# A change to a kernel

A Trainium2 kernel in raw Bass. Each change is traced through the code before it is run; then its result is given, and at the end why.

## The inputs

From the reference program:

~~~python
kernel_name = 'mk_recurrent_d1_jaxref_r4_53a5fc'
~~~

The reference program's inputs, by name, type and shape:

~~~text
L0_attn_x: float32 [1, 2048, 512]
L0_attn_Wq: float32 [512, 2048]
L0_attn_Wk: float32 [512, 2048]
L0_attn_Wv: float32 [512, 2048]
L0_attn_Wz: float32 [512, 2048]
L0_attn_Wa: float32 [512, 16]
L0_attn_Wb: float32 [512, 16]
L0_attn_conv_q_w: float32 [2048, 4]
L0_attn_conv_k_w: float32 [2048, 4]
L0_attn_conv_v_w: float32 [2048, 4]
L0_attn_norm_w: float32 [2048]
L0_attn_Wout: float32 [2048, 512]
L0_ffn_up_weight: float32 [2048, 512]
L0_ffn_down_weight: float32 [512, 2048]
L0_ffn_up_scale: float32 [2048]
L0_ffn_down_scale: float32 [512]
L0_ffn_output_scale: float32 [1]
~~~

## The kernel

This version passes the check below. Parts that the changes do not touch are left out, as marked.

~~~python
import concourse.bass as bass
from concourse import mybir
from contextlib import ExitStack
def gated_recurrent_block_kernel(
    nc: bass.Bass,
    x: bass.AP,
    wq: bass.AP,
    wk: bass.AP,
    wv: bass.AP,
    wz: bass.AP,
    wa: bass.AP,
    wb: bass.AP,
    conv_q: bass.AP,
    conv_k: bass.AP,
    conv_v: bass.AP,
    norm_w: bass.AP,
    wout: bass.AP,
    up_t: bass.AP,
    down_t: bass.AP,
    up_scale: bass.AP,
    down_scale: bass.AP,
    output_scale: bass.AP,
    masks: bass.AP,
    rope_cos: bass.AP,
    rope_sin: bass.AP,
    out: bass.AP,
):
# ... lines 28 to 31 left out
    P = 128
    S, HID = x.shape
    KT = HID // P
    HD = wq.shape[1]
    D = P
    H = HD // D
    FH = up_t.shape[1]
    FT = FH // P
    CH = 512
    G = S // CH
    BC = CH // P
    NB = S // P
    LAGS = 4
    HALO = LAGS - 1
    TAPS = 4
    BW = P + LAGS
    AB = 2 * H
    LN_EPS, RMS_EPS, NORM_FLOOR = 1e-5, 1e-6, 1e-24
    SCALE = float(D) ** -0.5
    C_ID, C_SEL, C_HALO, C_BAND, C_PER, C_WIN = 0, P, 2 * P, 3 * P, 3 * P + BW, 3 * P + BW + LAGS
    WIN = 2 * LAGS
    o_scratch = nc.dram_tensor("o_scratch", [HD, S], fp32).ap()
    rq_scratch = nc.dram_tensor("rq_scratch", [G, P + LAGS, BC], fp32).ap()
    def wait(eng, sem, count):
        if isinstance(count, int) and count <= 0:
            return
        eng.wait_ge(sem, count)
    top = ExitStack()
    with top:
        def sb(name, shape, dt=fp32, at=top):
            return at.enter_context(nc.sbuf_tensor(name, shape, dt))
        def sem(name, at=top):
            return at.enter_context(nc.semaphore(name))
        const = sb("const", [P, masks.shape[1]])
        neg_half = sb("neg_half", [P, 2 * NB])
        gap_x = sb("gap_x", [P, 16])
        x_hi = sb("x_hi", [P, KT, S], f32r)
        x_lo = sb("x_lo", [P, KT, S], f32r)
        sq_sum = sb("sq_sum", [P, S])
# ... lines 71 to 73 left out
        nw_sb = sb("nw_sb", [P, H])
# ... lines 75 to 88 left out
        def sum_squares(bank, blocks):
            for b in blocks:
                last = nc.tensor.matmul(bank[:, 2 * b:2 * b + 2], sq_sum[:, b * P:(b + 1) * P],
                                        ones[:, :], start=True, stop=True)
            return last
        ident = const[:, C_ID:C_ID + P]
        sel_own = const[:, C_SEL:C_SEL + P]
        sel_next = const[:, C_HALO:C_HALO + P]
        band = const[:, C_BAND:C_BAND + BW]
        period = const[:, C_PER:C_PER + LAGS]
# ... lines 99 to 105 stand in the diff
            gate0 = sb("gate0", [P, NB, H * LAGS], at=att)
            raw = {n: sb(f"raw_{n}", [P, KT, D], at=att) for n in "qkvz"}
            gap_w = sb("gap_w", [P, 24], at=att)
            w_hi = {n: sb(f"whi_{n}", [P, KT, D], f32r, at=att) for n in "qkvz"}
            w_lo = {n: sb(f"wlo_{n}", [P, KT, D], f32r, at=att) for n in "qkvz"}
            w_dram = {"q": wq, "k": wk, "v": wv, "z": wz}
            raw_in = {n: sem(f"raw_in_{n}", att) for n in "qkvz"}
            whi_done = {n: sem(f"whi_done_{n}", att) for n in "qkvz"}
            wlo_done = {n: sem(f"wlo_done_{n}", att) for n in "qkvz"}
            def w_slice(n, h):
                return w_dram[n].rearrange("(t p) n -> p t n", p=P)[:, :, bass.ds(h * D, D)]
            attention(nc, locals())
        ffn_and_output(nc, locals())
def attention(nc, env):
    (fp32, f32r, ALU, ACT, P, S, HID, KT, H, D, CH, G, BC, NB, LAGS, HALO, TAPS, BW, AB, SCALE, LN_EPS,
     NORM_FLOOR, WIN, sb, sem, wait) = (
# ... lines 122 to 132 stand in the diff
    NC = H * G
    HALF = D // 2
    with ExitStack() as ctx:
        cos = sb("cos", [P, S], at=ctx)
        sin = sb("sin", [P, S], at=ctx)
        y = {n: sb(f"y_{n}", [P, 2, CH], at=ctx) for n in "qkv"}
        rot = {"k": sb("rot_k", [P, S], at=ctx)}
        v_tok = sb("v_tok", [P, NB, D], at=ctx)
        coef = sb("coef", [P, 2, BC, BW], at=ctx)
        rot["q"] = sb("rot_q", [P, S + LAGS], at=ctx)
        u = {n: sb(f"u_{n}", [P, 2, CH + HALO], at=ctx) for n in "qkv"}
        swapped = {n: sb(f"swapped_{n}", [P, 2, CH], at=ctx) for n in "qk"}
# ... lines 145 to 147 left out
        rq_own = sb("rq_own", [P, LAGS, BC], at=ctx)
        gate_k = sb("gate_k", [P, G, BC, LAGS], at=ctx)
        gates = sb("gates", [P, BC, LAGS], at=ctx)
        z_act = sb("z_act", [P, 2, CH], at=ctx)
        out_sq = sb("out_sq", [P, CH], at=ctx)
# ... lines 153 to 159 stand in the diff
        homes = (flat(up_raw[:, :, :, :], 4), flat(down_raw[:, :, :, :], 4), flat(v_tok[:, :, :], 3),
                 rot["k"][:, :])
        xt = [home.rearrange("p (b d) -> p b d", b=BC) for home in homes]
        spare = flat(coef[:, :, :, :], 4)
        stats = spare[:, 0:6 * NB].rearrange("p (b n) -> p b n", b=NB)
# ... lines 165 to 167 left out
        by_act = [b for b in range(NB) if b >= AHEAD and (b - AHEAD) % 2 == 0]
        unused = y["v"]
        ab_raw, ab_hi, ab_lo = raw["z"], w_hi["z"], w_lo["z"]
        ab_t = rot["q"][0:AB, 0:S]
        ab = out_sq[:, :].rearrange("p (b n) -> p b n", b=NB)
# ... lines 173 to 180 stand in the diff
        small_in = sem("small_in", ctx)
        ab_zeroed = sem("ab_zeroed", ctx)
        root_set = sem("root_set", ctx)
        ab_in = sem("ab_in", ctx)
        stats_done = sem("stats_done", ctx)
# ... lines 186 to 203 left out
        prod_done = sem("prod_done", ctx)
        tanh_done = sem("tanh_done", ctx)
        gate_done = sem("gate_done", ctx)
        tables_in = sem("tables_in", ctx)
        cleared = sem("cleared", ctx)
# ... lines 209 to 223 left out
        rq_in = sem("rq_in", ctx)
        rq_masked = sem("rq_masked", ctx)
        rq_joined = sem("rq_joined", ctx)
        scores_done = sem("scores_done", ctx)
        gates_done = sem("gates_done", ctx)
# ... lines 229 to 234 stand in the diff
        sq_asked = sem("sq_asked", ctx)
        sq_added = sem("sq_added", ctx)
        block = ctx.enter_context(nc.Block())
        def back(h, g, k):
            h2, g2 = (h, g - k) if g >= k else (h - 1, g - k + G)
            if isinstance(h2, int) and not 0 <= h2 < H:
                return None
            return h2, g2
# ... lines 243 to 253 left out
        def is_start(h, g):
            return isinstance(h, int) and h == 0 and g == 0
        def is_tail(h, g, step):
            return isinstance(h, int) and h == H and g == step
        def is_last(h):
            return isinstance(h, int) and h >= H - 1
        def cols(g):
            return slice(g * CH, (g + 1) * CH)
        @block.sync
        def _(sp):
# ... lines 264 to 266 left out
            for b in range(BC):
                sp.dma_start(xt[0][:, b, :], x_view[:, b, :]).then_inc(x_in[b], 16)
                if b == 0:
                    sp.dma_start(const[:, :], env["masks"]).then_inc(const_in, 16)
# ... lines 271 to 274 left out
            for n in "qk":
                sp.dma_start(raw[n][:, :, :], w_slice(n, 0)).then_inc(raw_in[n], 16)
            load_x(2)
            load_x(3)
            sp.dma_start(raw["v"][:, :, :], w_slice("v", 0)).then_inc(raw_in["v"], 16)
            for n in "qkv":
                sp.dma_start(cw[n][:, :], env[f"conv_{n}"]).then_inc(small_in, 16)
            sp.dma_start(nw_sb[:, :], env["norm_w"]).then_inc(small_in, 16)
# ... lines 283 to 286 left out
            sp.dma_start(raw["z"][:, :, :], w_slice("z", 0)).then_inc(raw_in["z"], 16)
            wait(sp, turned_x, 2 * BC)
            def load_weights(n, h):
                wait(sp, wlo_done[n], h)
                sp.dma_start(raw[n][:, :, :], w_slice(n, h)).then_inc(raw_in[n], 16)
            def step(h, g):
# ... lines 293 to 299 left out
                if at := back(h, g, 1):
# ... lines 301 to 304 left out
                    sp.dma_start(rq_scratch[g1, P:P + LAGS, 0:BC - 1], own[0:LAGS, 1:BC]).then_inc(rq_stored, 16)
                    first = own[0:LAGS, 0:1] if g1 > 0 else rot["q"][0:LAGS, S:S + 1]
                    sp.dma_start(rq_scratch[(g1 - 1) % G, P:P + LAGS, BC - 1:BC], first,
# ... lines 308 to 315 left out
                if at := back(h, g, 2):
                    g2 = at[1]
                    wait(sp, rq_stored, 48 * (c if back(h, g, 1) else c - 1))
                    runs = bass.AP(tensor=rq_scratch.tensor, offset=rq_scratch[g2].offset,
                                   ap=[[LAGS * BC, P // LAGS], [0, LAGS], [1, WIN * BC]])
                    sp.dma_start(rq_win[:, g2 % 2, :, :].rearrange("p j b -> p (j b)"), runs).then_inc(rq_in, 16)
                if at := back(h, g, 3):
                    h3, g3 = at
                    wait(sp, o_done, c - 2)
                    sp.dma_start(o_scratch[bass.ds(h3 * D, D), cols(g3)], o_buf[:, g3 % 2, :]
# ... lines 326 to 332 stand in the diff
            def root_of_variance(b):
                before = len([i for i in by_act if i < b])
                if b in by_act:
                    pool.wait_ge(squares_summed, before + 1)
                    nc.gpsimd.tensor_scalar(rstd[:, b:b + 1], mean_var[:, b, 1:2], 1.0 / HID, LN_EPS,
                                            ALU.mult, ALU.add).then_inc(var_eps, 1)
                else:
                    pool.wait_ge(moments, b + 1 - before)
                    nc.gpsimd.tensor_scalar(rstd[:, b:b + 1], mean_var[:, b, 1:2], LN_EPS, None, ALU.add
                                            ).then_inc(var_eps, 1)
                pool.wait_ge(var_eps, b + 1)
                nc.gpsimd.tensor_tensor(rstd[:, b:b + 1], rstd[:, b:b + 1], neg_half[:, b:b + 1], ALU.pow
                                        ).then_inc(rstd_done, 1)
            def mean_from_sum(i):
                mean = mean_var[:, by_act[i], 0:1]
                pool.wait_ge(x_summed, i + 1)
                nc.gpsimd.tensor_scalar(mean, mean, -1.0 / HID, None, ALU.mult).then_inc(minus_mean, 1)
            nc.gpsimd.memset(neg_half[:, :], -0.5).then_inc(root_set, 1)
            nc.gpsimd.memset(ab_raw[:, :, :], 0.0).then_inc(ab_zeroed, 1)
            pool.wait_ge(root_set, 1)
            for b in range(BC):
                root_of_variance(b)
            mean_from_sum(0)
            nc.gpsimd.memset(ones[:, :], 1.0).then_inc(ones_set, 1)
# ... lines 357 to 362 stand in the diff
                                        ALU.subtract).then_inc(wlo_done[n], 1)
            for b in range(BC, NB):
                if b + 2 in by_act and b > BC:
                    mean_from_sum(by_act.index(b + 2))
                root_of_variance(b)
                if b == 2 * BC - 1:
                    pool.wait_ge(abw_hi, 1)
                    nc.gpsimd.tensor_tensor(ab_lo[:, :, :], ab_raw[:, :, :], ab_hi[:, :, :].bitcast(fp32),
                                            ALU.subtract).then_inc(abw_lo, 1)
                if b in (BC + 1, 2 * BC + 1, 3 * BC + 1):
                    split_lo("qkv"[b // BC - 1], 0)
# ... lines 374 to 380 stand in the diff
                    h1, g1 = at
                    blocks = slice(g1 * BC, (g1 + 1) * BC)
                    wait(pool, norms_done, c)
                    pool.sem_inc(norms_seen, 1)
                    nc.gpsimd.tensor_scalar(norms[:, g1 % 2, :], norms[:, g1 % 2, :], NORM_FLOOR, None, ALU.max
# ... lines 386 to 388 left out
                    nc.gpsimd.tensor_tensor(rnorm[:, g1 % 2, :], norms[:, g1 % 2, :],
                                            neg_half[:, 0:2 * BC], ALU.pow).then_inc(root_done, 1)
                    wait(pool, root_done, c)
                    if is_start(h, g - 1):
                        pool.wait_ge(gate_done, 2)
                    nc.gpsimd.tensor_tensor(
                        gate_k[:, g1, :, :], gate0[:, blocks, bass.ds(h1 * LAGS, LAGS)],
                        rnorm[:, g1 % 2, BC:2 * BC][:, :, None].broadcast_to([P, BC, LAGS]),
                        ALU.mult).then_inc(rnorm_done, 1)
                if g == 1 and back(h, g, 0) and not (isinstance(h, int) and h == 0):
# ... lines 399 to 402 left out
                if at := back(h, g, 2):
# ... lines 404 to 406 left out
                    nc.gpsimd.tensor_tensor(win, win, window[:, :, None].broadcast_to([P, WIN, BC]), ALU.mult
                                            ).then_inc(rq_masked, 1)
                    wait(pool, rq_masked, c - 1)
                    nc.gpsimd.tensor_tensor(rq_own[:, :, :], win[:, 0:LAGS, :], win[:, LAGS:WIN, :], ALU.add
                                            ).then_inc(rq_joined, 1)
                    wait(pool, rq_joined, c - 1)
                    wait(pool, rnorm_done, c - 1)
# ... lines 414 to 424 stand in the diff
        def _(act):
            def ab_out(g):
                act.wait_ge(ab_proj, g + 1)
                nc.scalar.activation(ab_t[:, g * CH:(g + 1) * CH], ab_banks[g % 2][0:AB, :], ACT.Copy
                                     ).then_inc(abt_done, 1)
            def sum_x(i):
# ... lines 431 to 434 left out
                nc.scalar.activation(unused[:, 0, :], xt[b // BC][:, b % BC, :], ACT.Copy,
                                     accum_out=mean_var[:, b, 0:1]).then_inc(x_summed, 1)
            def sum_squares_of_x(i):
# ... lines 438 to 441 left out
                nc.scalar.activation(unused[:, 1, :], xt[b // BC][:, b % BC, :], ACT.Square,
                                     bias=mean_var[:, b, 0:1], accum_out=mean_var[:, b, 1:2]
                                     ).then_inc(squares_summed, 1)
            for b in range(NB):
                if b == BC:
                    act.wait_ge(ab_in, 32)
                    nc.scalar.activation(ab_hi[:, :, :], ab_raw[:, :, :], ACT.Copy).then_inc(abw_hi, 1)
                act.wait_ge(turned_x, b + 1)
                nc.scalar.activation(x_hi[:, :, b * P:(b + 1) * P],
                                     turn_banks[b % 4].rearrange("p (t n) -> p t n", t=KT),
                                     ACT.Copy).then_inc(hi_done, 1)
# ... lines 453 to 456 left out
                if b % 3 == 2 and b // 3 < 3:
                    n = "qkv"[b // 3]
                    act.wait_ge(raw_in[n], 16)
                    nc.scalar.activation(w_hi[n][:, :, :], raw[n][:, :, :], ACT.Copy).then_inc(whi_done[n], 1)
                if b == 2 * BC + 1:
                    ab_out(0)
# ... lines 463 to 469 stand in the diff
                nc.scalar.activation(w_hi[n][:, :, :], raw[n][:, :, :], ACT.Copy).then_inc(whi_done[n], 1)
            def silu_and_tap(n, bank, h, g, c):
                wait(act, proj_done[n], c + 1)
                wait(act, conv_done[n], 3 * (c - 1))
                nc.scalar.activation(u[n][:, g % 2, HALO:], bank[:, :], ACT.Silu).then_inc(silu_done[n], 1)
# ... lines 475 to 481 left out
                if g < G - 1:
                    nc.scalar.activation(u[n][:, (g + 1) % 2, 0:HALO], bank[:, CH - HALO:CH], ACT.Silu
                                         ).then_inc(silu_done[n], 1)
                else:
                    nc.scalar.activation(u[n][:, 0, 0:HALO], rot["q"][:, S:S + HALO], ACT.Copy
                                         ).then_inc(silu_done[n], 1)
                nc.scalar.activation(y[n][:, g % 2, :], u[n][:, g % 2, 0:CH], ACT.Copy,
                                     scale=cw[n][:, bass.ds(h * TAPS, 1)]).then_inc(tap_done[n], 1)
# ... lines 490 to 493 left out
            act.wait_ge(raw_in["z"], 16)
            nc.scalar.activation(w_hi["z"][:, :, :], raw["z"][:, :, :], ACT.Copy).then_inc(whi_done["z"], 1)
            def copy_v(g1, c):
                wait(act, turned_v, c)
                wait(act, out_done, c - 3)
# ... lines 499 to 508 stand in the diff
                if at := back(h, g, 1):
                    g1 = at[1]
                    wait(act, turned_qk, c)
                    wait(act, rnorm_done, c - 2)
                    for i, bank in enumerate((bank_tqv, bank_tk)):
                        for b in range(BC):
                            block_of = bank[:, b * P:(b + 1) * P]
                            last = nc.scalar.activation(block_of, block_of, ACT.Square,
                                                        accum_out=norms[:, g1 % 2, i * BC + b:i * BC + b + 1])
                    last.then_inc(norms_done, 1)
                if front and not is_start(h, g):
                    silu_and_tap("q", bank_qv, h, g, c)
                    silu_and_tap("k", bank_kz, h, g, c)
                if back(h, g, 1) and not front:
# ... lines 523 to 540 stand in the diff
                    wait(act, o_done, c - 3)
                    bank = bank_qv if is_tail(h, g, 1) else bank_kz
# ... lines 543 to 550 stand in the diff
        @block.vector
        def _(dve):
            def moments_of(b):
                i = b - len([a for a in by_act if a < b])
                if b < BC:
                    dve.wait_ge(x_in[b], 16)
# ... lines 557 to 561 left out
            def normalize(b):
                part = xt[b // BC][:, b % BC, :]
                dve.wait_ge(rstd_done, b + 1)
                nc.vector.tensor_scalar(part, part, mean_var[:, b, 0:1], rstd[:, b:b + 1],
                                        ALU.add if b in by_act else ALU.subtract, ALU.mult
                                        ).then_inc(normed, 1)
            def x_low(b):
                dve.wait_ge(hi_done, b + 1)
                nc.vector.tensor_tensor(
                    x_lo[:, :, b * P:(b + 1) * P], turn_banks[b % 4].rearrange("p (t n) -> p t n", t=KT),
                    x_hi[:, :, b * P:(b + 1) * P].bitcast(fp32), ALU.subtract).then_inc(lo_done, 1)
# ... lines 573 to 581 left out
                    x_low(b - 4)
            def conv_tap(n, i, h, g, c):
                if i == 1:
                    wait(dve, tap_done[n], c + 1)
                else:
                    wait(dve, conv_done[n], 3 * c + i - 1)
# ... lines 588 to 593 stand in the diff
                    wait(dve, conv_done[n], 3 * c + 3)
                    wait(dve, scores_done, c - 3)
                    op = nc.vector.tensor_tensor(to, y[n][:, g % 2, :], cos[:, cols(g)], ALU.mult)
                elif i == 1:
                    wait(dve, swap_in[n][g % 2], 32 * (c // 2 + 1) if isinstance(c, int) else
                         c * 16 + (32 if g % 2 == 0 else 16))
                    op = nc.vector.tensor_tensor(sw, sw, sin[:, cols(g)], ALU.mult)
                else:
                    wait(dve, rope_done[n], 3 * c + 2)
                    op = nc.vector.tensor_tensor(to, to, sw, ALU.add)
                op.then_inc(rope_done[n], 1)
            def step(h, g):
                c = h * G + g
                if back(h, g, 0):
# ... lines 608 to 610 left out
                if is_start(h, g):
                    dve.wait_ge(ab_turned, 1)
                    nc.vector.tensor_copy(ab, bank_ab.rearrange("p (b n) -> p b n", b=NB)).then_inc(ab_done, 1)
# ... lines 614 to 616 left out
                    for r in range(LAGS):
                        nc.vector.tensor_scalar(bx[:, 0:NB, :, r], ab[:, :, H:AB], period[:, r:r + 1], None, ALU.mult
                                                ).then_inc(bx_done, 1)
                if is_start(h, g - 1):
                    for i in range(2):
                        blocks = slice(i * HALF_NB, (i + 1) * HALF_NB)
                        dve.wait_ge(picked, i + 1)
                        nc.vector.tensor_tensor(
                            gate0[:, blocks, :].rearrange("p b (h r) -> p b h r", h=H),
                            pick_banks[i].rearrange("p (b h r) -> p b h r", b=HALF_NB, h=H),
                            ab[:, blocks, 0:H][:, :, :, None].broadcast_to([P, HALF_NB, H, LAGS]),
# ... lines 628 to 639 stand in the diff
                if is_start(h, g - 1):
                    for i in range(2):
                        part = gate0[:, i * HALF_NB:(i + 1) * HALF_NB, :]
                        dve.wait_ge(tanh_done, i + 1)
                        nc.vector.tensor_scalar(part, part, 1.0, 0.5 * SCALE, ALU.add, ALU.mult
                                                ).then_inc(gate_done, 1)
                at2, at3 = back(h, g, 2), back(h, g, 3)
                if at2:
                    h2, g2 = at2
                    w = coef[:, g2 % 2, :, :]
                    wait(dve, scores_done, c - 1)
                    wait(dve, out_done, c - 2)
                    wait(dve, gates_done, c - 1)
                    nc.vector.tensor_tensor(
                        w.rearrange("p b (a r) -> p b a r", r=LAGS),
                        scores.rearrange("p b (a r) -> p b a r", r=LAGS),
                        gates[:, :, None, :].broadcast_to([P, BC, BW // LAGS, LAGS]),
# ... lines 657 to 669 stand in the diff
                                            ).then_inc(coef_done, 1)
            schedule(dve, step)
        @block.tensor
        def _(pe):
            def turn_x(b):
                pe.wait_ge(normed, b + 1)
                wait(pe, lo_done, b - 3)
                for t in range(KT):
                    last = nc.tensor.transpose(turn_banks[b % 4][:, t * P:(t + 1) * P],
                                               xt[b // BC][:, b % BC, t * P:(t + 1) * P], ident)
                last.then_inc(turned_x, 1)
            TERMS = 3 * KT
            def project_ab(g, terms=range(TERMS)):
# ... lines 683 to 686 left out
                for i in terms:
                    w, part = ((ab_hi, x_hi), (ab_lo, x_hi), (ab_hi, x_lo))[i // KT]
                    last = nc.tensor.matmul(ab_banks[g % 2], w[:, i % KT, :], part[:, i % KT, cols(g)],
                                            start=(i == 0), stop=(i == TERMS - 1))
                if terms[-1] == TERMS - 1:
                    last.then_inc(ab_proj, 1)
            def project(n, bank, h, g, c, terms=range(TERMS)):
                if terms[0] == 0:
                    wait(pe, wlo_done[n], h + 1)
                for i in terms:
                    w, part = ((w_hi, x_hi), (w_lo, x_hi), (w_hi, x_lo))[i // KT]
                    last = nc.tensor.matmul(bank[:, :], w[n][:, i % KT, :], part[:, i % KT, cols(g)],
                                            start=(i == 0), stop=(i == TERMS - 1))
                if terms[-1] == TERMS - 1:
                    last.then_inc(proj_done[n], 1)
            pe.wait_ge(const_in, 16)
            def first_q(terms):
# ... lines 704 to 710 left out
                for i in terms:
                    w, part = ((w_hi, x_hi), (w_lo, x_hi), (w_hi, x_lo))[i // KT]
                    last = nc.tensor.matmul(bank_qv[:, :], w["q"][:, i % KT, :], part[:, i % KT, cols(0)],
                                            start=(i == 0), stop=(i == TERMS - 1))
                if terms[-1] == TERMS - 1:
                    last.then_inc(proj_done["q"], 1)
            early, late = range(TERMS // 2), range(TERMS // 2, TERMS)
            for b in range(NB):
# ... lines 719 to 722 left out
                    project_ab(0, early if b == BC + 3 else late)
                elif b in (BC + 5, BC + 6):
                    project("k", bank_kz, 0, 0, 0, early if b == BC + 5 else late)
                elif b in (BC + 7, BC + 8):
                    project_ab(1, early if b == BC + 7 else late)
# ... lines 728 to 734 stand in the diff
                for b in range(BC):
                    last = nc.tensor.transpose(bank_tqv[:, b * P:(b + 1) * P],
                                               y["v"][:, g1 % 2, b * P:(b + 1) * P], ident)
                last.then_inc(turned_v, 1)
            def sum_values(g3, c):
# ... lines 740 to 754 stand in the diff
                front = back(h, g, 0)
                at1, at2, at3 = (back(h, g, k) for k in (1, 2, 3))
                if at1:
                    g1 = at1[1]
                    wait(pe, v_tok_done, c - 1)
                    wait(pe, norms_done, c - 1)
                    for n, bank in (("q", bank_tqv), ("k", bank_tk)):
                        wait(pe, conv_done[n], 3 * c)
                        for b in range(BC):
                            last = nc.tensor.transpose(bank[:, b * P:(b + 1) * P],
                                                       y[n][:, g1 % 2, b * P:(b + 1) * P], ident)
                    last.then_inc(turned_qk, 1)
                if front and not is_start(h, g):
                    wait(pe, silu_done["v"], 2 * c)
                    project("q", bank_qv, h, g, c)
                if is_start(h, g - 1):
                    pe.wait_ge(bx_done, LAGS + 1)
                    for i in range(2):
                        own = bx[:, i * HALF_NB:(i + 1) * HALF_NB, :, :].rearrange("p b h r -> p (b h r)")
                        after = bx[:, i * HALF_NB + 1:(i + 1) * HALF_NB + 1, :, :].rearrange(
                            "p b h r -> p (b h r)")
                        nc.tensor.matmul(pick_banks[i], sel_own, own, start=True, stop=False)
                        nc.tensor.matmul(pick_banks[i], sel_next, after, start=False, stop=True
                                         ).then_inc(picked, 1)
                if front and not is_start(h, g):
                    wait(pe, z_done, c - 2)
                    project("k", bank_kz, h, g, c)
                if front:
                    wait(pe, silu_done["q"], 2 * c + 2)
                    project("v", bank_qv, h, g, c)
                if is_start(h, g):
                    pe.wait_ge(abt_done, G)
                    for b in range(NB):
                        last = nc.tensor.transpose(bank_ab[:, b * AB:(b + 1) * AB], ab_t[:, b * P:(b + 1) * P],
                                                   ident[0:AB, 0:AB])
                    last.then_inc(ab_turned, 1)
                if at2 and not is_tail(h, g, 1):
                    if front:
# ... lines 793 to 798 left out
                if at3 and front:
                    sum_values(at3[1], c)
                if is_tail(h, g, 0):
# ... lines 802 to 804 left out
                if is_tail(h, g, 1):
                    pe.wait_ge(ones_set, 1)
                    pe.wait_ge(sq_added, 16 * (NC - BC + 1))
                    sum_squares(bank_tk, range(BC))
                if is_tail(h, g, 2):
                    pe.wait_ge(sq_added, 16 * (NC - BC + SQ_EARLY // BC))
                    sum_squares(bank_tk, range(BC, SQ_EARLY))
                    sum_values(at3[1], c)
                if at2:
# ... lines 814 to 818 left out
                    for b in range(BC):
                        at = (g2 * BC + b) * P
                        last = nc.tensor.matmul(scores[:, b, :], rot["k"][:, at:at + P], rot["q"][:, at:at + BW],
                                                start=True, stop=True)
                    last.then_inc(scores_done, 1)
                if is_tail(h, g, 1):
                    sum_values(at3[1], c)
            schedule(pe, step)
def ffn_and_output(nc, env):
    (fp32, f32r, ALU, ACT, P, S, HID, KT, H, D, HD, FT, CH, G, BC, NB, RMS_EPS, sb, sem, wait) = (
        env[n] for n in ("fp32", "f32r", "ALU", "ACT", "P", "S", "HID", "KT", "H", "D", "HD", "FT", "CH", "G",
                         "BC", "NB", "RMS_EPS", "sb", "sem", "wait"))
    (neg_half, x_hi, x_lo, us_sb, banks, pair, banks2, o_scratch, WG, up_raw, down_raw, up_in,
     down_in, load_ffn_weights, o_stored) = (
        env[n] for n in ("neg_half", "x_hi", "x_lo", "us_sb", "banks", "pair", "banks2",
# ... lines 834 to 839 left out
    with ExitStack() as ctx:
        gap_f = sb("gap_f", [P, 24], at=ctx)
        up_sign = sb("up_sign", [P, KT, FT * P], f32r, at=ctx)
        down_sign = sb("down_sign", [P, FT, HID], f32r, at=ctx)
        hid_hi = sb("hid_hi", [P, 2, CH], f32r, at=ctx)
        hid_lo = sb("hid_lo", [P, 2, CH], f32r, at=ctx)
        scale_row = sb("scale_row", [P, HID], at=ctx)
        relu = sb("relu", [P, 2, CH], at=ctx)
# ... lines 848 to 850 left out
        o_raw = sb("o_raw", [P, WR, CH], at=ctx)
        mean_sq = sb("mean_sq", [P, NB], at=ctx)
        rms = sb("rms", [P, NB], at=ctx)
        assert H == G * KT and HID == CH
        def wo_tile(part, a, t):
            return part[:, t, bass.ds(a * CH, CH)]
        o_hi, o_lo, y_out = hid_hi, hid_lo, g_buf
        x_res = up_raw[:, :, :, :].rearrange("p a t n -> p (a t n)").rearrange("p (b d) -> p b d", b=BC)
        g_res = down_raw[:, :, :, :].rearrange("p a t n -> p (a t n)").rearrange("p (b d) -> p b d", b=BC)
# ... lines 860 to 866 stand in the diff
        down_signed = sem("down_signed", ctx)
        up_done = sem("up_done", ctx)
        relu_done = sem("relu_done", ctx)
        hid_hi_done = sem("hid_hi_done", ctx)
        hid_lo_done = sem("hid_lo_done", ctx)
# ... lines 872 to 890 left out
        block = ctx.enter_context(nc.Block())
# ... lines 892 to 894 left out
        def out_chunks(eng, chunk):
            second, first = acc_sets[1], acc_sets[0]
# ... lines 897 to 902 left out
        def _(sp):
            def load_wout(a):
                for t in range(KT):
                    wait(sp, wo_lo_done, (a - 1) * KT + t + 1)
                    sp.dma_start(wo_raw[:, t, :], env["wout"][bass.ds((a * KT + t) * D, D), :]
                                 ).then_inc(wo_in[t], 16)
            def load_o(n, h):
                sp.dma_start(o_raw[:, h % WR, :], o_scratch[h * D:(h + 1) * D, bass.ds(n * CH, CH)]
                             ).then_inc(o_in[h % WR], 16)
            def store_g(n):
                wait(sp, g_done, (n + 1) * BC)
                sp.dma_start(g_scratch[:, bass.ds(n * BC, BC), :], g_buf[:, :, :]).then_inc(g_stored, 16)
            def store_y(n):
                for b in range(BC):
                    wait(sp, y_done, n * BC + b + 1)
                    sp.dma_start(out_view[:, bass.ds(n * BC + b, 1), :], y_out[:, b:b + 1, :]
                                 ).then_inc(y_stored, 16)
            def out_chunk(n):
                for h in range(H):
# ... lines 922 to 929 left out
                    if h == H // 2 + 4:
# ... lines 931 to 934 left out
                        sp.dma_start(x_res, x_view[:, bass.ds(n * BC, BC), :]).then_inc(x_res_in, 16)
                        sp.dma_start(g_res, g_scratch[:, bass.ds(n * BC, BC), :]).then_inc(g_res_in, 16)
# ... lines 937 to 956 left out
        def _(pool):
            pool.wait_ge(mean_done, 1)
            nc.gpsimd.tensor_tensor(rms[:, :], mean_sq[:, :], neg_half[:, 0:NB], ALU.pow).then_inc(rms_done, 1)
            for b in range(BC - 1):
                pool.wait_ge(acc_read, (2 * G - 1) * BC + b + 1)
                nc.gpsimd.tensor_tensor(y_out[:, b, :], y_out[:, b, :], x_res[:, b, :], ALU.add
                                        ).then_inc(y_done, 1)
        @block.scalar
        def _(act):
            def up_signs(i):
                act.wait_ge(up_in[i % 2], 16 * (i // 2 + 1))
                nc.scalar.activation(up_sign[:, :, i * WG * P:(i + 1) * WG * P], up_raw[:, i % 2, :, :],
# ... lines 969 to 973 left out
            def wout_hi(a, t):
                nc.scalar.activation(wo_tile(x_hi, a, t), wo_raw[:, t, :], ACT.Copy).then_inc(wo_hi_done, 1)
            def hidden(n, j, wout=None):
                i = n * FT + j
                if wout is not None:
# ... lines 979 to 985 stand in the diff
                nc.scalar.activation(hid_hi[:, j % 2, :], relu[:, j % 2, :], ACT.Copy).then_inc(hid_hi_done, 1)
                if wout is not None:
                    wout_hi(n - 1, wout)
            def silu_g(n, blocks=range(BC)):
                for b in blocks:
                    wait(act, acc_read, n * BC + b + 1)
                    nc.scalar.activation(g_buf[:, b, :], g_buf[:, b, :], ACT.Silu).then_inc(g_done, 1)
            def out_chunk(n):
                for h in range(H):
# ... lines 995 to 1003 left out
                    nc.scalar.activation(o_hi[:, h % 2, :], o_raw[:, h % WR, :], ACT.Copy).then_inc(o_hi_done, 1)
# ... lines 1005 to 1024 left out
        def _(dve):
            def wout_lo(a, t):
                wait(dve, wo_hi_done, a * KT + t + 1)
                nc.vector.tensor_tensor(wo_tile(x_lo, a, t), wo_raw[:, t, :],
                                        wo_tile(x_hi, a, t).bitcast(fp32), ALU.subtract
                                        ).then_inc(wo_lo_done, 1)
            def split_hidden(n, j):
# ... lines 1032 to 1034 left out
                nc.vector.tensor_tensor(hid_lo[:, j % 2, :], relu[:, j % 2, :],
                                        hid_hi[:, j % 2, :].bitcast(fp32), ALU.subtract
                                        ).then_inc(hid_lo_done, 1)
            def read_acc(n, blocks=range(BC)):
                wait(dve, down_done, (n + 1) * FT)
                wait(dve, g_stored, 16 * n)
                for b in blocks:
                    nc.vector.tensor_tensor(g_buf[:, b, :], acc[b], scale_row[:, :], ALU.mult
                                            ).then_inc(acc_read, 1)
            def finish(n, b, sums, last=False):
                if last:
# ... lines 1046 to 1052 left out
                nc.vector.scalar_tensor_tensor(
                    y_out[:, b, :], sums[b], rms[:, bass.ds(n * BC + b, 1)], g_res[:, b, :],
                    ALU.mult, ALU.mult).then_inc(acc_read, 1)
                if last and b < BC - 1:
                    return
                wait(dve, acc_read, (G + n) * BC + b + 1)
                if last:
                    dve.wait_ge(y_done, NB - 1)
                nc.vector.tensor_tensor(y_out[:, b, :], y_out[:, b, :], x_res[:, b, :], ALU.add
# ... lines 1062 to 1081 left out
            nc.vector.tensor_scalar(scale_row[:, :], scale_row[:, :], out_scale[:, 0:1], None, ALU.mult
                                    ).then_inc(scaled, 1)
            dve.wait_ge(sq_total, 1)
            nc.vector.tensor_scalar(
                mean_sq[:, :], bank_sq[:, 0:2 * NB].rearrange("p (b r) -> p b r", r=2)[:, :, 0],
                1.0 / HD, RMS_EPS, ALU.mult, ALU.add).then_inc(mean_done, 1)
# ... lines 1088 to 1098 left out
            for b in range(BC):
                finish(G - 1, b, acc_sets[(G - 1) % 2], last=True)
        @block.tensor
        def _(pe):
            def up(n, j):
                i = n * FT + j
                if is_first(n):
                    wait(pe, up_signed, j // WG + 1)
# ... lines 1107 to 1113 stand in the diff
            def down(n, j):
                if is_first(n):
                    wait(pe, down_signed, j // WG + 1)
                wait(pe, hid_lo_done, n * FT + j + 1)
                for b in range(BC):
                    if j == 0 and is_first(n) and b == 3:
# ... lines 1120 to 1122 left out
                    for part in (hid_hi, hid_lo):
                        last = nc.tensor.matmul(acc[b], part[:, j % 2, b * P:(b + 1) * P],
                                                down_sign[:, j, :], start=(j == 0 and part is hid_hi),
                                                stop=(j == FT - 1 and part is hid_lo))
                last.then_inc(down_done, 1)
# ... lines 1128 to 1134 left out
            def project(h, b, sums):
                for k, (part, w) in enumerate(((o_hi, x_hi), (o_lo, x_hi), (o_hi, x_lo))):
                    last = nc.tensor.matmul(sums[b], part[:, h % 2, b * P:(b + 1) * P],
                                            wo_tile(w, h // KT, h % KT),
                                            start=(h == 0 and k == 0), stop=(h == H - 1 and k == 2))
                return last
            def out_chunk(n, sums, sums_before):
                is_final = isinstance(n, int) and n == G - 1
                for h in range(H - 2 if is_final else H):
# ... lines 1144 to 1146 left out
                    for b in range(BC):
# ... lines 1148 to 1151 left out
                        last = project(h, b, sums)
                    last.then_inc(proj_used, 1)
                if is_final:
                    for b, h in ((0, H - 2), (1, H - 2), (0, H - 1), (1, H - 1),
                                 (2, H - 2), (2, H - 1), (3, H - 2), (3, H - 1)):
                        wait(pe, o_lo_done, n * H + h + 1)
                        last = project(h, b, sums)
                        if h == H - 1:
                            last.then_inc(last_done, 1)
# ... lines 1161 to 1167 left out
def shape_constants(seq, head, lags):
# ... lines 1169 to 1171 left out
    after = own + 128
    band = np.arange(128 + lags)[None, :] - p[:, None]
    masks = np.concatenate([
# ... lines 1175 to 1177 left out
        (band >= 0) & (band < lags),
# ... lines 1179 to 1223 left out
~~~

## The check

Each version is built for the chip and then run in the instruction-level simulator with its race detector on. The run must end, and the outputs must be finite and agree with the reference within bounds. A version can fail by a data race, a semaphore race, a deadlock, NaN or inf, wrong values, a read of memory that it has not written, or a refusal by the build. The simulator fills memory that was never written with NaN and refuses most reads of bytes that still belong to an earlier tile.

## Change 1, to the kernel above

~~~diff
--- before.py
+++ after.py
@@ -99,7 +99,8 @@
         window = const[:, C_WIN:C_WIN + WIN]
         banks = [top.enter_context(nc.psum_tensor(f"bank{i}", [P, 512], fp32)) for i in range(4)]
         pair = top.enter_context(nc.psum_tensor("bank45", [P, 1024], fp32))
-        banks2 = [top.enter_context(nc.psum_tensor(f"bank{i}", [P, 512], fp32)) for i in (6, 7)]
+        halves = top.enter_context(nc.psum_tensor("bank67", [P, 1024], fp32))
+        banks2 = [halves[:, 0:512], halves[:, 512:1024]]
         att = ExitStack()
         with att:
             cw = {n: sb(f"cw_{n}", [P, H * TAPS], at=att) for n in "qkv"}
@@ -122,11 +123,11 @@
         env[n] for n in ("fp32", "f32r", "ALU", "ACT", "P", "S", "HID", "KT", "H", "D", "CH", "G", "BC", "NB",
                          "LAGS", "HALO", "TAPS", "BW", "AB", "SCALE", "LN_EPS", "NORM_FLOOR", "WIN", "sb",
                          "sem", "wait"))
-    (const, neg_half, x_hi, x_lo, sq_sum, ident, sel_own, sel_next, band, period, window, banks, pair, banks2, cw,
+    (const, neg_half, x_hi, x_lo, sq_sum, ident, sel_own, sel_next, band, period, window, banks, pair, banks2, halves, cw,
      gate0, raw, w_hi, w_lo, raw_in, whi_done, wlo_done, w_slice, nw_sb, us_sb, o_scratch, up_raw, down_raw, ones,
      ones_set, o_stored, rq_scratch) = (
         env[n] for n in ("const", "neg_half", "x_hi", "x_lo", "sq_sum", "ident", "sel_own", "sel_next", "band",
-                         "period", "window", "banks", "pair", "banks2", "cw", "gate0", "raw", "w_hi", "w_lo", "raw_in",
+                         "period", "window", "banks", "pair", "banks2", "halves", "cw", "gate0", "raw", "w_hi", "w_lo", "raw_in",
                          "whi_done", "wlo_done", "w_slice", "nw_sb", "us_sb", "o_scratch", "up_raw",
                          "down_raw", "ones", "ones_set", "o_stored", "rq_scratch"))
     sum_squares, SQ_EARLY = env["sum_squares"], env["SQ_EARLY"]
@@ -153,7 +154,10 @@
         o_buf = sb("o_buf", [P, 2, CH], at=ctx)
         bank_qv, bank_kz = banks[0], banks[1]
         bank_tqv, bank_tk = banks[2], banks[3]
-        bank_out = banks2[0]
+        HALF_CH = CH // 2
+        two = halves[:, :].rearrange("p (a n) -> p a n", a=2)
+        out_sums, out_begin, out_spill = two[:, :, 0:HALF_CH], two[:, :, 0:LAGS], two[:, :, HALF_CH:HALF_CH + LAGS]
+        carry = sb("carry", [P, 2 * G + 1, LAGS], at=ctx)
         scores = pair[:, :].rearrange("p (b n) -> p b n", b=BC)[:, :, 0:BW]
         def flat(t, dims):
             return t if dims == 2 else t.rearrange("p a b -> p (a b)" if dims == 3 else "p a b c -> p (a b c)")
@@ -173,8 +177,8 @@
         bx = flat(v_tok[:, :, :], 3)[:, 0:(NB + 1) * H * LAGS].rearrange(
             "p (b h r) -> p b h r", b=NB + 1, h=H)
         turn_banks = (banks[2][:, :], banks[3][:, :], pair[:, 0:CH], pair[:, CH:2 * CH])
-        ab_banks = (banks2[0][:, :], banks2[1][:, :])
-        bank_ab, pick_banks = pair[:, 0:CH], (pair[:, CH:2 * CH], banks2[0][:, :])
+        ab_banks = (banks2[0], banks2[1])
+        bank_ab, pick_banks = pair[:, 0:CH], (pair[:, CH:2 * CH], banks2[0])
         HALF_NB = NB // 2
         const_in = sem("const_in", ctx)
         x_in = [sem(f"x_in{i}", ctx) for i in range(BC + G - 1)]
@@ -229,6 +233,8 @@
         gated = sem("gated", ctx)
         coef_done = sem("coef_done", ctx)
         out_done = sem("out_done", ctx)
+        spill_saved = sem("spill_saved", ctx)
+        out_joined = sem("out_joined", ctx)
         out_sq_done = sem("out_sq_done", ctx)
         z_done = sem("z_done", ctx)
         o_done = sem("o_done", ctx)
@@ -326,7 +332,7 @@
                                  ).then_inc(o_stored[g3 % 2], 16)
             for i in range(2):
                 env["load_ffn_weights"](sp, i)
-            sp.wait_ge(cleared, 5)
+            sp.wait_ge(cleared, 6)
             schedule(sp, step)
         @block.gpsimd
         def _(pool):
@@ -357,6 +363,7 @@
             for n in "qkv":
                 nc.gpsimd.memset(u[n][:, 0, 0:HALO], 0.0).then_inc(cleared, 1)
             nc.gpsimd.memset(rot["q"][:, S:S + LAGS], 0.0).then_inc(cleared, 1)
+            nc.gpsimd.memset(carry[:, 0, :], 0.0).then_inc(cleared, 1)
             def split_lo(n, h):
                 wait(pool, whi_done[n], h + 1)
                 nc.gpsimd.tensor_tensor(w_lo[n][:, :, :], raw[n][:, :, :], w_hi[n][:, :, :].bitcast(fp32),
@@ -374,7 +381,7 @@
             nc.gpsimd.memset(sq_sum[:, :], 0.0).then_inc(cleared, 1)
             split_lo("z", 0)
             pool.wait_ge(const_in, 16)
-            pool.wait_ge(cleared, 5)
+            pool.wait_ge(cleared, 6)
             def step(h, g):
                 c = h * G + g
                 if at := back(h, g, 1):
@@ -414,11 +421,14 @@
                     wait(pool, gated, c - 2)
                     nc.gpsimd.tensor_tensor(gates[:, :, :], rq_own[:, :, :].rearrange("p r b -> p b r"),
                                             gate_k[:, g2, :, :], ALU.mult).then_inc(gates_done, 1)
-                if at := back(h, g, 3):
-                    g3 = at[1]
-                    wait(pool, out_sq_done, c - 2)
+                front = back(h, g, 0)
+                for k in (4, 3):
+                    at = back(h, g, k)
+                    if not at or (front and k == 3) or (not front and k == 4 and not is_tail(h, g, 0)):
+                        continue
+                    wait(pool, out_sq_done, c - k + 1)
                     pool.sem_inc(sq_asked, 1)
-                    nc.gpsimd.dma_start(sq_sum[:, cols(g3)], out_sq[:, :], accum_op=ALU.add
+                    nc.gpsimd.dma_start(sq_sum[:, cols(at[1])], out_sq[:, :], accum_op=ALU.add
                                         ).then_inc(sq_added, 16)
             schedule(pool, step)
         @block.scalar
@@ -463,7 +473,7 @@
                 if b == 3 * BC + 2:
                     ab_out(1)
             act.wait_ge(small_in, 16 * 5)
-            act.wait_ge(cleared, 5)
+            act.wait_ge(cleared, 6)
             def split_hi(n, h, c):
                 wait(act, raw_in[n], 16 * (h + 1))
                 wait(act, proj_done[n], c + 1)
@@ -499,10 +509,16 @@
                 nc.scalar.activation(v_tok[:, g1 * BC:(g1 + 1) * BC, :],
                                      bank_tqv[:, :].rearrange("p (b d) -> p b d", b=BC),
                                      ACT.Copy).then_inc(v_tok_done, 1)
-            def square_out(c):
+            def save_spill(g3, c):
                 wait(act, out_done, c - 2)
-                wait(act, sq_added, 16 * (c - 3))
-                nc.scalar.activation(out_sq[:, :], bank_out[:, :], ACT.Square).then_inc(out_sq_done, 1)
+                wait(act, out_joined, c - 3)
+                nc.scalar.activation(carry[:, 2 * g3 + 1:2 * g3 + 3, :], out_spill, ACT.Copy
+                                     ).then_inc(spill_saved, 1)
+            def square_out(c, k):
+                wait(act, o_done, c - k + 1)
+                wait(act, sq_added, 16 * (c - k))
+                nc.scalar.activation(out_sq[:, :].rearrange("p (a n) -> p a n", a=2), out_sums, ACT.Square
+                                     ).then_inc(out_sq_done, 1)
             def step(h, g):
                 c = h * G + g
                 front = back(h, g, 0)
@@ -523,18 +539,13 @@
                     copy_v(back(h, g, 1)[1], c)
                 if g == 3 and not is_last(h):
                     split_hi("q", h + 1, c)
+                if back(h, g, 4) and (front or is_tail(h, g, 0)):
+                    square_out(c, 4)
                 if front:
                     silu_and_tap("v", bank_qv, h, g, c)
                 if g == 3 and not is_last(h):
                     split_hi("k", h + 1, c)
                     split_hi("v", h + 1, c)
-                if back(h, g, 3) and not front:
-                    square_out(c)
-                if is_start(h, g - 1):
-                    for i in range(2):
-                        part = gate0[:, i * HALF_NB:(i + 1) * HALF_NB, :]
-                        act.wait_ge(prod_done, i + 1)
-                        nc.scalar.activation(part, part, ACT.Tanh, scale=0.5).then_inc(tanh_done, 1)
                 if at := back(h, g, 2):
                     g2 = at[1]
                     wait(act, proj_done["z"], c - 1)
@@ -543,8 +554,15 @@
                     nc.scalar.activation(z_act[:, g2 % 2, :], bank[:, :], ACT.Silu).then_inc(z_done, 1)
                 if back(h, g, 1) and front:
                     copy_v(back(h, g, 1)[1], c)
-                if back(h, g, 3) and front:
-                    square_out(c)
+                if is_start(h, g - 1):
+                    for i in range(2):
+                        part = gate0[:, i * HALF_NB:(i + 1) * HALF_NB, :]
+                        act.wait_ge(prod_done, i + 1)
+                        nc.scalar.activation(part, part, ACT.Tanh, scale=0.5).then_inc(tanh_done, 1)
+                if at := back(h, g, 3):
+                    save_spill(at[1], c)
+                    if not front:
+                        square_out(c, 3)
                 if g == 1 and front and not (isinstance(h, int) and h == 0):
                     split_hi("z", h, c - 2)
             schedule(act, step)
@@ -588,6 +606,10 @@
                 nc.vector.scalar_tensor_tensor(
                     y[n][:, g % 2, :], u[n][:, g % 2, i:i + CH], cw[n][:, bass.ds(h * TAPS + i, 1)],
                     y[n][:, g % 2, :], ALU.mult, ALU.add).then_inc(conv_done[n], 1)
+            def join_out(g3, c):
+                wait(dve, spill_saved, c - 2)
+                nc.vector.tensor_tensor(out_begin, out_begin, carry[:, 2 * g3:2 * g3 + 2, :], ALU.add
+                                        ).then_inc(out_joined, 1)
             def rope(n, i, g, c):
                 to, sw = rot[n][:, cols(g)], swapped[n][:, g % 2, :]
                 if i == 0:
@@ -628,12 +650,16 @@
                             ALU.mult).then_inc(prod_done, 1)
                 if is_start(h, g):
                     dve.wait_ge(tables_in, 32)
+                if back(h, g, 3) and not back(h, g, 0):
+                    join_out(back(h, g, 3)[1], c)
                 if back(h, g, 0):
                     rope("q", 0, g, c)
                     rope("k", 0, g, c)
                     conv_tap("v", 1, h, g, c)
                     conv_tap("v", 2, h, g, c)
                     conv_tap("v", 3, h, g, c)
+                    if back(h, g, 3):
+                        join_out(back(h, g, 3)[1], c)
                     for i in (1, 2):
                         rope("q", i, g, c)
                         rope("k", i, g, c)
@@ -657,13 +683,14 @@
                         ALU.mult).then_inc(gated, 1)
                 if at3:
                     h3, g3 = at3
-                    wait(dve, out_sq_done, c - 2)
+                    wait(dve, out_joined, c - 2)
                     wait(dve, z_done, c - 2)
                     wait(dve, o_stored[g3 % 2], 16 * ((c - 3) // 2) if isinstance(c, int) else
                          8 * (c - 3) - (8 if g3 % 2 else 0))
-                    nc.vector.scalar_tensor_tensor(o_buf[:, g3 % 2, :], bank_out[:, :],
-                                                   nw_sb[:, bass.ds(h3, 1)], z_act[:, g3 % 2, :],
-                                                   ALU.mult, ALU.mult).then_inc(o_done, 1)
+                    nc.vector.scalar_tensor_tensor(
+                        o_buf[:, g3 % 2, :].rearrange("p (a n) -> p a n", a=2), out_sums,
+                        nw_sb[:, bass.ds(h3, 1)], z_act[:, g3 % 2, :].rearrange("p (a n) -> p a n", a=2),
+                        ALU.mult, ALU.mult).then_inc(o_done, 1)
                 if at2:
                     wait(dve, gated, c - 1)
                     nc.vector.tensor_tensor(w, w, band[:, None, :].broadcast_to([P, BC, BW]), ALU.mult
@@ -728,7 +755,7 @@
                 elif b in (BC + 9, BC + 10):
                     project_ab(2, early if b == BC + 9 else late)
             project_ab(3)
-            pe.wait_ge(cleared, 5)
+            pe.wait_ge(cleared, 6)
             def turn_v(g1, c):
                 wait(pe, norms_done, c)
                 wait(pe, conv_done["v"], 3 * c)
@@ -740,15 +767,12 @@
                 wait(pe, coef_done, c - 2)
                 wait(pe, v_tok_done, c - 2)
                 wait(pe, o_done, c - 3)
-                if g3 > 0:
-                    nc.tensor.matmul(bank_out[:, 0:LAGS], v_tok[:, g3 * BC - 1, :],
-                                     coef[:, (g3 - 1) % 2, BC - 1, P:BW], start=True, stop=False,
-                                     skip_group_check=True)
+                wait(pe, out_sq_done, c - 3)
                 for b in range(BC):
-                    width = BW if b < BC - 1 else P
-                    last = nc.tensor.matmul(bank_out[:, b * P:b * P + width], v_tok[:, g3 * BC + b, :],
-                                            coef[:, g3 % 2, b, 0:width], start=(b == 0 and g3 == 0),
-                                            stop=(b == BC - 1), skip_group_check=True)
+                    at = b % 2 * P
+                    last = nc.tensor.matmul(two[:, b // 2, at:at + BW], v_tok[:, g3 * BC + b, :],
+                                            coef[:, g3 % 2, b, :], start=(b % 2 == 0),
+                                            stop=(b % 2 == 1), skip_group_check=True)
                 last.then_inc(out_done, 1)
             def step(h, g):
                 c = h * G + g
@@ -860,7 +884,7 @@
         up_banks = banks2
         bank_sq = banks[3]
         acc = [bank[:, :] for bank in banks]
-        acc_sets = ([pair[:, 0:512], pair[:, 512:1024], banks2[0][:, :], banks2[1][:, :]], acc)
+        acc_sets = ([pair[:, 0:512], pair[:, 512:1024], banks2[0], banks2[1]], acc)
         scale_in = sem("scale_in", ctx)
         scaled = sem("scaled", ctx)
         up_signed = sem("up_signed", ctx)
@@ -979,7 +1003,7 @@
                     wait(act, wo_in[wout], 16 * n)
                 wait(act, up_done, i + 1)
                 wait(act, hid_lo_done, i - 1)
-                nc.scalar.activation(relu[:, j % 2, :], up_banks[j % 2][:, :], ACT.Relu,
+                nc.scalar.activation(relu[:, j % 2, :], up_banks[j % 2], ACT.Relu,
                                      scale=us_sb[:, j:j + 1]).then_inc(relu_done, 1)
                 wait(act, relu_done, i + 1)
                 wait(act, down_done, i - 1)
@@ -1107,7 +1131,7 @@
                 wait(pe, relu_done, i - 1)
                 for k in range(2 * KT):
                     part, t = (x_hi, x_lo)[k // KT], k % KT
-                    last = nc.tensor.matmul(up_banks[j % 2][:, :], up_sign[:, t, j * P:(j + 1) * P],
+                    last = nc.tensor.matmul(up_banks[j % 2], up_sign[:, t, j * P:(j + 1) * P],
                                             part[:, t, bass.ds(n * CH, CH)],
                                             start=(k == 0), stop=(k == 2 * KT - 1))
                 last.then_inc(up_done, 1)
~~~

### Trace

1. Hunks in order.
- PSUM: `halves` "bank67" [P,1024] replaces two tensors; `banks2` become APs. `halves` is unpacked in attention.
- `two`, `out_sums`, `out_begin`, `out_spill` and SBUF `carry` [P, 2G+1, LAGS]; `bank_out` goes.
- `ab_banks`, `pick_banks`, `acc_sets` and `up_banks` users lose `[:, :]`.
- Semaphores `spill_saved` and `out_joined` are new; `cleared` waits go 5 to 6, with one more memset.
- Pool: the squares DMA moves to lag 4, with lags 4 and 3 at tail 0.
- ACT: `save_spill`; `square_out(c, k)` after `o_done`; tanh moves after `copy_v`.
- DVE: `join_out`; `o_done` waits for `out_joined`.
- PE: `sum_values` has no cross-group matmul, writes width BW, and waits on `out_sq_done`.

2. Shapes. `ab` needs NB·2H = 512 and `assert H == G * KT and HID == CH` gives KT = 4. S = 2048, NB = 16, H = 16, G = 4, BC = 4 fit, so NC = 64. `two` is [P,2,512]; each half is one 2 KiB bank. b=0 writes columns 0..131, b=1 writes 128..259; the largest end is 260 ≤ 512, so each matmul stays in one bank.

3. Is accumulation right? b=0 starts with `start=(b % 2 == 0)`, clearing that bank's bits. b=1 adds on 128..131, where bits are set, and overwrites 132..259, where they are clear. The Trainium skill's PSUM page states this rule per column. b=2 and b=3 repeat it in the other bank. Every column 0..259 is written, so `out_spill` (256..259) is defined.

4. Does the carry go to the right place? Group g3 saves halves 0 and 1 to slots 2g3+1, 2g3+2; join reads 2g3, 2g3+1. g3=0: slot 0 (zero) and own slot 1. g3=1: slot 2, from group 0's half 1, and slot 3. g3=3: slots 6, 7; the save ends at slot 8, inside 9. The old extra matmul computed the same `v_tok[g3*BC-1]` times `coef[..., P:BW]`. The next head's group 0 reads slot 0 again, never overwritten. Slot 8 is never read.

5. Is the last block's `coef` P:BW written at all? DVE writes all of `w` with width BW, from scores over `rot["q"][:, at:at+BW]`; at = 1920 reaches 2051, the cleared columns. Yes.

6. Ordering on banks 6 and 7. At step c=3: PE `out_done` = 1; ACT waits 1, saves; `spill_saved` = 1; DVE waits c-2 = 1, joins; `out_joined` = 1; the product waits for 1, then `o_done` = 1. At c=4, `square_out(4,4)` waits `o_done` ≥ 1; PE waits `o_done` ≥ 1 and `out_sq_done` ≥ 1. Thus PE, ACT and DVE take turns and no bank collision is open. The removed DVE wait on `out_sq_done` is replaced by ACT waiting on `o_done`. The carry WAR: a save at c waits `out_joined` c-3, that is all earlier joins.

7. Operands. The join has one PSUM input and one SBUF input, writing fp32 PSUM. The final `scalar_tensor_tensor` has one PSUM tensor, SBUF `z_act` and a pointer scalar, all starting at partition 0. Here GpSimd touches `carry`, `out_sq` and `sq_sum`, none of them in PSUM. Legal.

8. `cleared`: three `u`, `rot["q"]`, `carry`, `sq_sum` make six; sp, pool, act and pe all wait 6. DVE reads slot 0 only after `spill_saved`, which ACT posts after waiting for 6. Closed.

9. Space. Printed tensors: top about 92.6 KB with the aliases `up_raw`/`down_raw` at 8 KiB each; att 29,536 bytes; ctx about 89 KB through `o_buf`. The running sum is about 211,140 bytes, `carry` adds 144, giving about 211,290 against about 212,800. A few small tensors are in left-out lines, and the margin is about 1.5 KB. It fits as far as printed lines show.

10. Does moving tanh expose `v_tok`? `bx` lies in `v_tok`, and `copy_v` at c=1 overwrites its first 512 floats. Before, tanh waited `prod_done`, hence `picked`, ahead of `copy_v`. Now `copy_v` has only `turned_v` ≥ 1. The pick matmuls read `bx`; the `turn_v` call is in left-out lines, but every left-out line of PE's step follows the pick block, so `turned_v` comes from later PE work. TensorE matmuls start and end in program order by the skill's TensorE page, so `bx` has been read. The order now rests on that queue alone, and holds.
Does tanh's delay block anyone? `gate_done` waits on tanh; Pool's `gate_k` waits on `gate_done`; ACT's silu v and `copy_v` at step 1 need PE and earlier norms, not those. No cycle.

11. Cycle in a middle step, c=20. ACT `square_out` (o_done ≥ 17, DVE step 19; sq_added ≥ 256, Pool step 19) comes before silu v. PE `sum_values` waits `out_sq_done` ≥ 17, met by that. DVE does conv v, then join, waiting on ACT's save, waiting on PE's sums, which need `coef_done` 18 from DVE step 19. ACT's z silu and `copy_v` before the save need PE only, and older DVE work. No loop. Symbolic heads begin after head 0, as lag 3 at g=0 already requires.

12. Tail, c=64. Index 60 is squared with k=4: `o_done` ≥ 61, `sq_added` ≥ 16·60, giving `out_sq_done` 61. `sum_values` waits 61. Then save, DVE join (first in its step), product `o_done` 62; `square_out(64,3)` waits 62 and `sq_added` 16·61, which Pool's k=4 DMA supplies after `out_sq_done` 61. Pool's k=3 then waits 62. c=65: k=4 is skipped; k=3 waits `o_done` 63, `sq_added` 16·62. c=66 gives 64. Each index is squared and added once. PE's `16 * (NC - BC + 1)` = 16·61 is met by Pool step 64, which covers index 60, group 0's last.
At c=65 PE sums last, after scores; DVE joins first. `sum_values` needs `coef_done` 63, `o_done` 62 and `out_sq_done` 62, all from step 64. No cycle there.

13. One spot remains: at c=64 ACT runs `copy_v` (`turned_v` ≥ 64) before `square_out(64,4)`. If PE issued `sum_values` ahead of `turn_v`, they would wait on each other. PE's tail-0 lines are left out; the printed lines do not show that order, so no fault follows.

14. `out_sq` aliases `ab`; the last read of `ab` is at step 1, while the first square is now at c=4. The FFN uses of the AP forms are the same bytes, after the block ends.

15. Weighing: no printed line gives a race, wrong carry or bad count. The riskiest access is `out_begin` rewritten in PSUM between ACT's save and PE's next sums; `wait(dve, spill_saved, c - 2)` with PE's `wait(pe, out_sq_done, c - 3)` closes it. The residual risks are the tail-0 order on PE and the space margin. The forecast is a pass.

Verdict before the run: it passes the check (chance of passing: 80 in 100).

### Result

The version passed the check. It also gave the right result on a Trainium2 chip.

## Why change 1 passed

A near version failed with a data race:

~~~text
PsumBankConflict: PSUM bank conflict (core 0): Activation READ(bank67) and the earlier DVE READ(bank67) both use PSUM bank 6, partitions 0-31, and nothing orders them: the earlier instruction is DVE instruction #127 and engine Activation is only synchronized with DVE instructions through #121.
[cut]
~~~

From that version to this one:

~~~diff
--- before.py
+++ after.py
@@ -516,5 +516,5 @@
                                      ).then_inc(spill_saved, 1)
             def square_out(c, k):
-                wait(act, out_joined, c - k + 1)
+                wait(act, o_done, c - k + 1)
                 wait(act, sq_added, 16 * (c - k))
                 nc.scalar.activation(out_sq[:, :].rearrange("p (a n) -> p a n", a=2), out_sums, ACT.Square
@@ -684,4 +684,5 @@
                 if at3:
                     h3, g3 = at3
+                    wait(dve, out_joined, c - 2)
                     wait(dve, z_done, c - 2)
                     wait(dve, o_stored[g3 % 2], 16 * ((c - 3) // 2) if isinstance(c, int) else
~~~

The place most easily broken is the pair of readers of `out_sums`. DVE's product reads it for `o_buf`, and ACT's Square reads the same two banks for `out_sq`. Reads count as well: the Trainium skill's PSUM page says two different engines on one bank and quadrant collide, ScalarE read with VectorE read included. That rule decides the case, and the message applies it.

Here `wait(act, o_done, c - k + 1)` puts the Square after the product. At c=4 it needs `o_done` ≥ 1, the product of index 0. PE's `wait(pe, o_done, c - 3)` and `wait(pe, out_sq_done, c - 3)` then hold the next sums back until both reads are done.

The near version waited on `out_joined` at that place, which fires at the join, before the product. Its message reports an ACT read and an earlier DVE read of bank 6, with ACT synchronized only through DVE #121 while the read is #127. The message names neither operation. Likely #121 is the join and #127 the product: the printed DVE code between them issues four `rope` operations and the `gated` multiply, five instructions, which fits the gap of six.

The repair also adds `wait(dve, out_joined, c - 2)` before the product. That line makes DVE wait for its own join to finish before the product reads the sums; it does not order ACT's read after the product, and the printed part of the message does not report that pair.

The kernel before the change ordered the readers the other way, through `wait(dve, out_sq_done, c - 2)`.

The trace in hindsight. The forecast was right. Step 6 decided it: "The removed DVE wait on `out_sq_done` is replaced by ACT waiting on `o_done`" describes the line whose absence the near version's message reports. The near version also lacked the product's wait on `out_joined`, which step 6 counts as "the product waits for 1". Step 15 ranked a different access as riskiest, the join's write to `out_begin`.

The recount agrees: nine carry slots (144 bytes), `cleared` at six, `o_done` ≥ 17 and `sq_added` ≥ 256 at c=20, and 16·61 at the tail.

Steps 9 and 13 rested on left-out lines, and step 10 assumed there that `turn_v` is called. The pass settles that the space fits and that the tail-0 order does not deadlock. The chip run gave the right result too.

To carry over. When a change moves one of two engines' reads of the same PSUM bank, check that the moved read is ordered after the other engine's last access to that bank, not only after an earlier step of that engine, even if both only read.
